# A change to a kernel

A Trainium2 kernel in Tile. Each change is traced through the code before it is run; then its result is given, and at the end why.

## The inputs

The reference program's inputs, by name, type and shape:

~~~text
x: float32 [4, 512, 256]
ctx_1024: float32 [4, 512, 256]
g_xattn: float32 [2]
g_ffn: float32 [2]
L0_xattn_wq: float32 [256, 256]
L0_xattn_bq: float32 [256]
L0_xattn_wk: float32 [256, 256]
L0_xattn_bk: float32 [256]
L0_xattn_wv: float32 [256, 256]
L0_xattn_bv: float32 [256]
L0_xattn_wo: float32 [256, 256]
L0_xattn_bo: float32 [256]
L0_xattn_pos_bias: float32 [512, 512]
L0_xattn_gamma: float32 [256]
L0_xattn_beta: float32 [256]
L0_xattn_w1: float32 [256, 1024]
L0_xattn_b1: float32 [1024]
L0_xattn_w2: float32 [1024, 256]
L0_xattn_b2: float32 [256]
L0_ffn_w_router: float32 [8, 256]
L0_ffn_w1_stack: float32 [8, 256, 256]
L0_ffn_w2_stack: float32 [8, 256, 256]
L0_ffn_ws1: float32 [512, 256]
L0_ffn_ws2: float32 [256, 512]
L1_xattn_Wq: float32 [256, 256]
L1_xattn_Wk: float32 [256, 256]
L1_xattn_Wv: float32 [256, 256]
L1_xattn_gru_wih: float32 [768, 256]
L1_xattn_gru_whh: float32 [768, 256]
L1_xattn_gru_bih: float32 [768]
L1_xattn_gru_bhh: float32 [768]
L1_xattn_slot_norm_w: float32 [256]
L1_xattn_input_norm_w: float32 [256]
L1_ffn_router_w: float32 [8, 256]
L1_ffn_gate_w: float32 [8, 256, 512]
L1_ffn_gate_b: float32 [8, 512]
L1_ffn_up_w: float32 [8, 256, 512]
L1_ffn_up_b: float32 [8, 512]
L1_ffn_down_w: float32 [8, 512, 256]
L1_ffn_down_b: float32 [8, 256]
~~~

## The kernel

This version passes the check below. Parts that the changes do not touch are left out, as marked.

~~~python
from contextlib import ExitStack
import concourse.bass as bass
import concourse.tile as tile
from concourse import mybir
from concourse.masks import make_identity
from concourse._compat import with_exitstack
FP = mybir.dt.float32
AF = mybir.ActivationFunctionType
ALU = mybir.AluOpType
AX = mybir.AxisListType
P = 128
B, T, D = 4, 512, 256
NT = T // P
ND = D // P
H = 1024
NH = H // P
E = 8
FS = 512
FF = 512
# ... lines 20 to 25 stand in the diff
    "bq": 2, "bk": 2, "b1": NH, "snw": 2, "inw": 2, "bih": 6, "bhh": 6,
    "gate_b": E * NFF, "up_b": E * NFF,
}
COL_AT = {}
_at = 0
for _k, _n in COL_VECS.items():
    COL_AT[_k] = _at
    _at += _n
COL_W = _at
@with_exitstack
def flamingo_kernel(
    ctx: ExitStack, tc: tile.TileContext,
    x, cx, rows, cols, wqkvo, pos_bias, w1, w2,
    router0, w1_stack, w2_stack, ws1, ws2,
    wqkv1, wih, whh,
    router1, gate_w, up_w, down_w, down_b, out,
):
# ... lines 43 to 49 stand in the diff
    ps_tok = ctx.enter_context(tc.tile_pool(name="ps_tok", bufs=2, space=PSUM))
    def mm_tile():
        return ps_mm.tile([P, T], FP, tag="mm", name="mm")
    def tr_tile():
        return ps_tr.tile([P, T], FP, tag="tr", name="tr")
    def tok_tile():
        return ps_tok.tile([P, 2, D], FP, tag="tok", name="tok")
    def chunked(w):
        return w.rearrange("(n p) f -> p n f", p=P)
    def load_w(name, *parts):
        n = sum(w.shape[0] // P for w in parts)
        f = parts[0].shape[1]
        t = wst.tile([P, n, f], FP, tag="w", name=name)
        at = 0
        for w in parts:
            k = w.shape[0] // P
            nc.sync.dma_start(out=t[:, at : at + k, :], in_=chunked(w))
            at += k
        return t
    xs, cs = [], []
    for b in range(B):
        xt = const.tile([P, NT, D], FP, tag=f"x{b}", name=f"x{b}")
        ct = const.tile([P, NT, D], FP, tag=f"c{b}", name=f"c{b}")
        xs.append(xt)
        cs.append(ct)
    def load_tokens(b):
        nc.sync.dma_start(out=xs[b], in_=chunked(x[b]))
        nc.sync.dma_start(out=cs[b], in_=chunked(cx[b]))
    load_tokens(0)
    row_t = const.tile([P, ROW_W], FP, tag="rows", name="row_t")
    nc.scalar.dma_start(out=row_t, in_=rows.partition_broadcast(P))
    col_t = const.tile([P, COL_W], FP, tag="cols", name="col_t")
    nc.scalar.dma_start(out=col_t, in_=cols)
    ident = const.tile([P, P], FP, tag="ident", name="ident")
    make_identity(nc, ident)
    ones = const.tile([P, P], FP, tag="ones", name="ones")
    nc.gpsimd.memset(ones, 1.0)
    mhalf = const.tile([P, NT], FP, tag="mhalf", name="mhalf")
    nc.gpsimd.memset(mhalf, -0.5)
    rev = const.tile([P, E], FP, tag="rev", name="rev")
    for e in range(E):
        nc.gpsimd.memset(rev[:, e : e + 1], float(E - e))
    def row(name):
        i = ROW_VECS.index(name) * D
        return row_t[:, i : i + D]
    def row_b(name, n=NT):
        return row(name).unsqueeze(1).to_broadcast([P, n, D])
    def col(name, i):
        j = COL_AT[name] + i
        return col_t[:, j : j + 1]
    tg = const.tile([P, 4], FP, tag="tg", name="tg")
    nc.scalar.activation(tg, row_t[:, ROW_W - 4 :], AF.Tanh)
    nbq = const.tile([P, ND], FP, tag="nbq", name="nbq")
    nc.vector.tensor_scalar(
        nbq, col_t[:, COL_AT["bq"] : COL_AT["bq"] + ND], -1.0, None, ALU.mult
    )
    brz = const.tile([P, 4], FP, tag="brz", name="brz")
    nc.vector.tensor_tensor(
# ... lines 108 to 113 stand in the diff
    wqkv1_t = const.tile([P, 3 * ND, D], FP, tag="wqkv1", name="wqkv1_t")
    flip = [0]
    def evac(dst, src):
        flip[0] ^= 1
        if flip[0]:
            nc.scalar.copy(dst, src)
        else:
            nc.vector.tensor_copy(dst, src)
    def rsqrt4(dst, src, mul, eps):
        ve = small.tile([P, NT], FP, tag="ve", name="ve")
        nc.vector.tensor_scalar(ve, src, mul, eps, ALU.mult, ALU.add)
        nc.gpsimd.tensor_tensor(dst, ve, mhalf, ALU.pow)
    def layernorm(dst, src):
        st = small.tile([P, NT, 6], FP, tag="st", name="st")
        mv = small.tile([P, NT, 2], FP, tag="mv", name="mv")
        for i in range(NT):
            nc.vector.bn_stats(st[:, i, :], src[:, i, :])
            nc.vector.bn_aggr(mv[:, i, :], st[:, i, :])
        rs = small.tile([P, NT], FP, tag="rs", name="rs")
        rsqrt4(rs, mv[:, :, 1], 1.0, 1e-5)
        for i in range(NT):
            nc.vector.tensor_scalar(
                dst[:, i, :], src[:, i, :], mv[:, i, 0:1], rs[:, i : i + 1],
                ALU.subtract, ALU.mult,
            )
    def transpose_tokens(dst, src):
        for c in range(ND):
            tp = tr_tile()
            for i in range(NT):
                nc.tensor.transpose(
                    tp[:, i * P : (i + 1) * P], src[:, i, c * P : (c + 1) * P], ident
                )
            evac(dst[:, c, :], tp)
    def project(acc, pairs):
        for k, (lhsT, rhs) in enumerate(pairs):
            nc.tensor.matmul(acc, lhsT, rhs, start=(k == 0), stop=(k == len(pairs) - 1))
    def feat(w, at, c):
# ... lines 151 to 206 stand in the diff
        wqkvo_t = ap.tile([P, 4 * ND, D], FP, tag="wqkvo", name="wqkvo_t")
        nc.sync.dma_start(out=wqkvo_t, in_=chunked(wqkvo))
        for b in range(1, B):
            load_tokens(b)
        ewT = ap.tile([P, NT, T], FP, tag="ewT", name="ewT")
        pw = ap.tile([P, NT, T], FP, tag="h1T", name="pw", bufs=2)
        nc.scalar.dma_start(out=pw, in_=chunked(pos_bias))
        w1_t = load_w("w1_t", w1)
        w2_t = load_w("w2_t", w2)
# ... lines 216 to 221 stand in the diff
                base=WIN - 1, channel_multiplier=1, pattern=[[P, NT], [-1, T]],
            )
            nc.gpsimd.affine_select(
                out=pw, in_=pw, compare_op=ALU.is_ge, fill=0.0,
                base=WIN - 1, channel_multiplier=-1, pattern=[[-P, NT], [1, T]],
            )
            nm = small.tile([P, NT], FP, tag="nm", name="nm")
            nc.vector.tensor_reduce(nm, pw, AX.X, ALU.max, negate=True)
            for i in range(NT):
                nc.scalar.activation(pw[:, i, :], pw[:, i, :], AF.Exp, bias=nm[:, i : i + 1])
            for j in range(NT):
                tp = tr_tile()
                for i in range(NT):
                    nc.tensor.transpose(
                        tp[:, i * P : (i + 1) * P], pw[:, i, j * P : (j + 1) * P], ident
                    )
                evac(ewT[:, j, :], tp)
        def wq(c, o):
            return feat(wqkvo_t, c, o)
        def wk(c, o):
            return feat(wqkvo_t, ND + c, o)
# ... lines 243 to 247 left out
        def a1(b):
            emb = ap.tile([P, NT, D], FP, tag="emb", name="emb", bufs=3)
            layernorm(emb, xs[b])
            nc.gpsimd.tensor_tensor(emb, emb, cs[b], ALU.add)
# ... lines 252 to 254 left out
            for o in range(ND):
                kp = mm_tile()
                project(kp, [(wk(c, o), embT[:, c, :]) for c in range(ND)])
                mk = small.tile([P, 1], FP, tag="mk", name="mk")
                nc.vector.tensor_reduce(mk, kp, AX.X, ALU.max)
                nc.vector.tensor_tensor(mk, mk, col("bk", o), ALU.add)
                nb = small.tile([P, 1], FP, tag="nb", name="nb")
                nc.vector.tensor_tensor(nb, col("bk", o), mk, ALU.subtract)
                nc.scalar.activation(ekT[:, o, :], kp, AF.Exp, bias=nb)
            enq = ap2.tile([P, ND, T], FP, tag="enq", name="enq")
            for o in range(ND):
                qp = mm_tile()
                project(qp, [(wq(c, o), embT[:, c, :]) for c in range(ND)])
                nc.scalar.activation(enq[:, o, :], qp, AF.Exp, bias=nbq[:, o : o + 1], scale=-1.0)
            ek = ap2.tile([P, NT, D], FP, tag="ek", name="ek")
            ekv = ap2.tile([P, NT, D], FP, tag="ekv", name="ekv")
            for g in range(NT // 2):
                two = slice(2 * g, 2 * g + 2)
                vp = tok_tile()
                for k in range(2):
                    project(
                        vp[:, k, :],
                        [(tokens(embT, c, 2 * g + k), wv(c)) for c in range(ND)],
                    )
                nc.vector.tensor_tensor(ekv[:, two, :], vp, row_b("bv", 2), ALU.add)
                tp = tr_tile()
# ... lines 281 to 290 left out
        def a2(b):
            emb, ek, ekv, enq = A[b]
            yT = ap.tile([P, ND, T], FP, tag="yT", name="yT")
            for o in range(ND):
                dp = mm_tile()
                project(dp, [(feat(ek, j, o), ewT[:, j, :]) for j in range(NT)])
                npm = mm_tile()
                project(npm, [(feat(ekv, j, o), ewT[:, j, :]) for j in range(NT)])
                t1 = ap2.tile([P, T], FP, tag="t1", name="t1")
                nc.vector.scalar_tensor_tensor(t1, enq[:, o, :], 1.0, dp, ALU.add, ALU.mult)
                nc.vector.reciprocal(t1, t1)
                nc.vector.tensor_tensor(yT[:, o, :], npm, t1, ALU.mult)
            for g in range(NT // 2):
                op = tok_tile()
                for k in range(2):
                    project(
                        op[:, k, :],
                        [(tokens(yT, c, 2 * g + k), wo(c)) for c in range(ND)],
                    )
                two = slice(2 * g, 2 * g + 2)
                nc.vector.tensor_tensor(emb[:, two, :], op, emb[:, two, :], ALU.add)
            layernorm(emb, emb)
            nc.gpsimd.tensor_tensor(emb, emb, row_b("gamma"), ALU.mult)
            nc.gpsimd.tensor_tensor(emb, emb, row_b("beta"), ALU.add)
            aT = ap2.tile([P, ND, T], FP, tag="aT", name="aT")
            transpose_tokens(aT, emb)
            nc.gpsimd.tensor_tensor(emb, emb, row_b("b2"), ALU.add)
            A[b] = [emb, aT]
        def a3(b):
            emb, aT = A.pop(b)
            halves = []
            for hh in range(2):
                h1T = ap.tile([P, NH // 2, T], FP, tag="h1T", name="h1T", bufs=2)
                halves.append(h1T)
                for f in range(NH // 2):
                    fc = hh * (NH // 2) + f
                    hp = mm_tile()
                    project(hp, [(feat(w1_t, c, fc), aT[:, c, :]) for c in range(ND)])
                    nc.scalar.activation(h1T[:, f, :], hp, AF.Relu, bias=col("b1", fc))
            for g in range(NT // 2):
                fp = tok_tile()
                for k in range(2):
                    project(
                        fp[:, k, :],
                        [
                            (tokens(halves[fc // 4], fc % 4, 2 * g + k), w2_t[:, fc, :])
                            for fc in range(NH)
                        ],
                    )
                two = slice(2 * g, 2 * g + 2)
                nc.vector.tensor_tensor(emb[:, two, :], fp, emb[:, two, :], ALU.add)
            layernorm(emb, emb)
            nc.gpsimd.tensor_tensor(emb, emb, row_b("gamma"), ALU.mult)
            nc.gpsimd.tensor_tensor(emb, emb, row_b("beta"), ALU.add)
            nc.vector.scalar_tensor_tensor(
                xs[b], emb, tg[:, 0:1], xs[b], ALU.mult, ALU.add
            )
        window()
        for s in range(B + 2):
            if s < B:
                a1(s)
            if 0 <= s - 1 < B:
# ... lines 353 to 363 stand in the diff
    with tc.tile_pool(name="b1", bufs=1) as bp1, tc.tile_pool(name="b2", bufs=2) as bp2:
        def relu2(dst, hp):
# ... lines 366 to 381 stand in the diff
                project(hp, [(feat(ws_t, c, f), xnT[:, c, :]) for c in range(ND)])
                relu2(hs[:, f, :], hp)
            for g in range(NT // 2):
                op = tok_tile()
                for k in range(2):
                    project(
                        op[:, k, :],
# ... lines 389 to 423 stand in the diff
        cp = st_c.enter_context(tc.tile_pool(name="c1", bufs=1))
        cp2 = st_c.enter_context(tc.tile_pool(name="c2", bufs=2))
        scale = float(D) ** -0.5
        hTs, kTs = [], []
        def c0(b):
            sq = cp2.tile([P, D], FP, tag="sqt", name="sqt")
            ss = small.tile([P, NT], FP, tag="ss", name="ss")
            for i in range(NT):
                nc.scalar.activation(sq, cs[b][:, i, :], AF.Square, accum_out=ss[:, i : i + 1])
            rs = small.tile([P, NT], FP, tag="rs", name="rs")
            rsqrt4(rs, ss, 1.0 / D, 1e-6)
            for i in range(NT):
                nc.vector.tensor_scalar(
                    cs[b][:, i, :], cs[b][:, i, :], rs[:, i : i + 1], None, ALU.mult
                )
            pT = cp.tile([P, ND, T], FP, tag="pT", name="pT")
            for c in range(ND):
                tp = tr_tile()
                for i in range(NT):
                    nc.tensor.transpose(
                        tp[:, i * P : (i + 1) * P], cs[b][:, i, c * P : (c + 1) * P], ident
                    )
                nc.vector.tensor_scalar(pT[:, c, :], tp, col("inw", c), None, ALU.mult)
            kT = cp.tile([P, ND, T], FP, tag=f"kT{b}", name=f"kT{b}")
            for o in range(ND):
                kp = mm_tile()
                project(kp, [(feat(wqkv1_t, ND + c, o), pT[:, c, :]) for c in range(ND)])
                evac(kT[:, o, :], kp)
            for g in range(NT // 2):
                vp = tok_tile()
                for k in range(2):
                    project(
                        vp[:, k, :],
                        [
                            (tokens(pT, c, 2 * g + k), wqkv1_t[:, 2 * ND + c, :])
# ... lines 459 to 461 left out
                evac(cs[b][:, 2 * g : 2 * g + 2, :], vp)
            kTs.append(kT)
        def c0s(b):
            s0 = cp.tile([P, NT, D], FP, tag="u", name="s0")
            layernorm(s0, xs[b])
            hT = cp.tile([P, ND, T], FP, tag=f"hT{b}", name=f"hT{b}")
            transpose_tokens(hT, s0)
            hTs.append(hT)
        C = {}
        def c1(b):
# ... lines 472 to 474 left out
            sp = tok_tile().rearrange("p a b -> p (a b)")[:, :NT]
            for i in range(NT):
                project(
                    sp[:, i : i + 1], [(tokens(sq, c, i), ones[:, 0:1]) for c in range(ND)]
                )
            rs = small.tile([P, NT], FP, tag="rs", name="rs")
            rsqrt4(rs, sp, 1.0 / D, 1e-6)
            dg = cp2.tile([P, NT, P], FP, tag="dg", name="dg")
            bp = tr_tile()
            for i in range(NT):
                nc.vector.tensor_scalar(dg[:, i, :], ident, rs[:, i : i + 1], None, ALU.mult)
# ... lines 486 to 498 left out
            ex = cp2.tile([P, NT, T], FP, tag="ex", name="ex")
            vs = cp2.tile([P, NT, D + 1], FP, tag="vs", name="vs")
            for j in range(NT):
# ... lines 502 to 511 left out
                nc.vector.tensor_scalar(
                    vs[:, j, 0:D], v[:, j, :], vs[:, j, D : D + 1], None, ALU.mult
                )
            u = cp.tile([P, NT, D], FP, tag="u", name="u")
            for i in range(NT):
                up = tok_tile().rearrange("p a b -> p (a b)")[:, : D + 1]
                project(up, [(tokens(ex, j, i), vs[:, j, :]) for j in range(NT)])
                rd = small.tile([P, 1], FP, tag="rd", name="rd")
                nc.vector.tensor_scalar(rd, up[:, D : D + 1], 1e-6, None, ALU.add)
                nc.vector.reciprocal(rd, rd)
                nc.vector.tensor_scalar(u[:, i, :], up[:, 0:D], rd, None, ALU.mult)
# ... lines 523 to 525 left out
        def c2(b, last):
            hT, uT = hTs[b], C.pop(b)
# ... lines 528 to 530 left out
            for g in range(4):
                gp = mm_tile()
                project(gp, [(feat(w, c, g), a) for w, c, a in xg + hg])
                nc.scalar.activation(rz[:, g, :], gp, AF.Sigmoid, bias=brz[:, g : g + 1])
            news = []
            for o in range(ND):
                hp = mm_tile()
                project(hp, [(feat(w, c, 4 + o), a) for w, c, a in hg])
                xp = mm_tile()
                project(xp, [(feat(w, c, 4 + o), a) for w, c, a in xg])
                n = cp2.tile([P, T], FP, tag="n", name="n")
                nc.vector.scalar_tensor_tensor(
                    n, hp, col("bhh", 4 + o), rz[:, o, :], ALU.add, ALU.mult
                )
                nc.vector.tensor_tensor(n, xp, n, ALU.add)
                nc.scalar.activation(n, n, AF.Tanh, bias=col("bih", 4 + o))
                news.append(n)
            for o in range(ND):
                h, n, z = hT[:, o, :], news[o], rz[:, 2 + o, :]
                nc.gpsimd.tensor_tensor(h, h, n, ALU.subtract)
                nc.gpsimd.tensor_tensor(h, h, z, ALU.mult)
                nc.vector.tensor_tensor(h, h, n, ALU.add)
            if last:
                for g in range(NT // 2):
                    tp = tr_tile()
                    for k in range(2):
                        for c in range(ND):
                            nc.tensor.transpose(
                                tp[:, k * D + c * P : k * D + (c + 1) * P],
                                tokens(hT, c, 2 * g + k), ident,
                            )
                    dst = xs[b][:, 2 * g : 2 * g + 2, :].rearrange("p a b -> p (a b)")
                    nc.vector.scalar_tensor_tensor(
                        dst, tp, tg[:, 1:2], dst, ALU.mult, ALU.add
                    )
        for b in range(B):
            c0(b)
        for b in range(B):
            c0s(b)
        steps = [(it, b) for it in range(ITERS) for b in range(B)]
        for s in range(len(steps) + 1):
            if s < len(steps):
                c1(steps[s][1])
# ... lines 574 to 600 stand in the diff
            for g in range(NT // 2):
                op = tok_tile()
                for k in range(2):
                    i = 2 * g + k
                    nc.tensor.matmul(
# ... lines 606 to 661 stand in the diff
    from concourse.bass_utils import run_bass_kernel_spmd
    a = {k: np.asarray(v) for k, v in inputs.items()}
    x0 = {k[len("L0_xattn_") :]: v for k, v in a.items() if k.startswith("L0_xattn_")}
    x1 = {k[len("L1_xattn_") :]: v for k, v in a.items() if k.startswith("L1_xattn_")}
    def chunks(v):
        return v.reshape(-1, P).T
    col_src = {
        "bq": x0["bq"], "bk": x0["bk"], "b1": x0["b1"],
        "snw": x1["slot_norm_w"], "inw": x1["input_norm_w"],
        "bih": x1["gru_bih"], "bhh": x1["gru_bhh"],
        "gate_b": a["L1_ffn_gate_b"], "up_b": a["L1_ffn_up_b"],
    }
    arrays = {
        "x": a["x"],
        "cx": a["ctx_1024"],
        "rows": np.concatenate([x0[n] for n in ROW_VECS] + [a["g_xattn"], a["g_ffn"]]),
        "cols": np.concatenate([chunks(col_src[n]) for n in COL_VECS], axis=1),
        "wqkvo": np.concatenate([x0[n] for n in ("wq", "wk", "wv", "wo")], axis=0),
# ... lines 680 to 683 left out
        "w1_stack": a["L0_ffn_w1_stack"].transpose(0, 2, 1).reshape(E * D, D),
        "w2_stack": a["L0_ffn_w2_stack"].transpose(0, 2, 1).reshape(E * D, D),
        "ws1": a["L0_ffn_ws1"].T,
        "ws2": a["L0_ffn_ws2"].T,
        "wqkv1": np.concatenate([x1[n].T for n in ("Wq", "Wk", "Wv")], axis=0),
# ... lines 689 to 691 left out
        "gate_w": a["L1_ffn_gate_w"],
        "up_w": a["L1_ffn_up_w"],
        "down_w": a["L1_ffn_down_w"],
# ... lines 695 to 698 left out
    args = [
        nc.dram_tensor(k, v.shape, mybir.dt.from_np(v.dtype), kind="ExternalInput").ap()
        for k, v in arrays.items()
    ]
    args.append(nc.dram_tensor("out", (B, T, D), FP, kind="ExternalOutput").ap())
# ... lines 704 to 707 left out
~~~

## The check

Each version is built for the chip and then run in the instruction-level simulator with its race detector on. The run must end, and the outputs must be finite and agree with the reference within bounds. A version can fail by a data race, a semaphore race, a deadlock, NaN or inf, wrong values, a read of memory that it has not written, or a refusal by the build. The simulator fills memory that was never written with NaN and refuses most reads of bytes that still belong to an earlier tile. Tile gives a tile its slot at its first write; tiles of one tag take their slots in the order in which the code first writes them, while other ready work may be reordered; a deadlock over slots is found when the kernel is built.

## Change 1, to the kernel above

~~~diff
--- before.py
+++ after.py
@@ -20,6 +20,13 @@
 NFF = FF // P
 WIN = 64
 ITERS = 3
+N = B * T
+BLK = 256
+KB = BLK // P
+CAP = N
+NBLK = (2 * N - E) // BLK + E
+ROWS = E * CAP + BLK
+I32 = mybir.dt.int32
 ROW_VECS = ["bv", "bo", "gamma", "beta", "b2"]
 ROW_W = len(ROW_VECS) * D + 4
 COL_VECS = {
@@ -43,7 +50,7 @@
     nc = tc.nc
     PSUM = bass.MemoryType.PSUM
     const = ctx.enter_context(tc.tile_pool(name="const", bufs=1))
-    wst = ctx.enter_context(tc.tile_pool(name="wst", bufs=6))
+    wst = ctx.enter_context(tc.tile_pool(name="wst", bufs=5))
     small = ctx.enter_context(tc.tile_pool(name="small", bufs=4))
     ps_mm = ctx.enter_context(tc.tile_pool(name="ps_mm", bufs=4, space=PSUM))
     ps_tr = ctx.enter_context(tc.tile_pool(name="ps_tr", bufs=2, space=PSUM))
@@ -108,6 +115,30 @@
         brz, col_t[:, COL_AT["bih"] : COL_AT["bih"] + 4],
         col_t[:, COL_AT["bhh"] : COL_AT["bhh"] + 4], ALU.add,
     )
+    tri = const.tile([P, P], FP, tag="tri", name="tri")
+    nc.gpsimd.memset(tri, 1.0)
+    nc.gpsimd.affine_select(
+        out=tri, in_=tri, compare_op=ALU.is_gt, fill=0.0,
+        base=0, channel_multiplier=-1, pattern=[[1, P]],
+    )
+    def iota(name, pattern, shape):
+        t = const.tile(shape, FP, tag=name, name=name)
+        nc.gpsimd.iota(t, pattern, channel_multiplier=0, allow_small_or_imprecise_dtypes=True)
+        return t
+    region = iota("region", [[CAP, E]], [P, E])
+    full = iota("full", [[0, E], [BLK, E]], [P, E, E])
+    slot = iota("slot", [[1, NBLK], [0, E]], [P, NBLK, E])
+    upto = const.tile([P, E, E], FP, tag="upto", name="upto")
+    nc.gpsimd.memset(upto, 1.0)
+    nc.gpsimd.affine_select(
+        out=upto, in_=upto, compare_op=ALU.is_ge, fill=0.0,
+        base=0, channel_multiplier=0, pattern=[[1, E], [-1, E]],
+    )
+    dram = ctx.enter_context(tc.tile_pool(name="dram", bufs=1, space=bass.MemoryType.DRAM))
+    zero = const.tile([P, D], FP, tag="zero", name="zero")
+    nc.gpsimd.memset(zero, 0.0)
+    sorted_x = dram.tile([ROWS, D], FP, tag="sorted_x", name="sorted_x")
+    sorted_y = dram.tile([NBLK * BLK, D], FP, tag="sorted_y", name="sorted_y")
     rw0 = const.tile([P, ND, E], FP, tag="rw0", name="rw0")
     rw1 = const.tile([P, ND, E], FP, tag="rw1", name="rw1")
     db = const.tile([E, D], FP, tag="db", name="db")
@@ -151,56 +182,219 @@
         return w[:, at, c * P : (c + 1) * P]
     def tokens(aT, c, i):
         return aT[:, c, i * P : (i + 1) * P]
-    def route(xnT, rw, norm_eps):
-        lp = tok_tile().rearrange("p a b -> p (a b)")[:, : NT * E]
-        for i in range(NT):
-            project(
-                lp[:, i * E : (i + 1) * E],
-                [(tokens(xnT, c, i), rw[:, c, :]) for c in range(ND)],
-            )
-        shape = [P, NT, E]
-        def s8(tag):
-            return small.tile(shape, FP, tag=tag, name=tag, bufs=2)
-        def s1(tag):
-            return small.tile([P, NT], FP, tag=tag, name=tag, bufs=2)
-        def bc(a):
-            return a.unsqueeze(2).to_broadcast(shape)
-        def pick(src, mx, tag):
-            cand = s8(tag + "c")
-            nc.vector.tensor_tensor(cand, src, bc(mx), ALU.is_equal)
+    class Experts:
+        def __init__(self, name, rw, norm_eps):
+            self.name, self.rw, self.norm_eps = name, rw, norm_eps
+            self.xs, self.ys = sorted_x, sorted_y
+            self.base = const.tile([P, E], FP, tag=f"{name}base", name=f"{name}base")
+            nc.vector.tensor_copy(self.base, region)
+            self.row, self.w, self.hots, self.back = [], [], [], []
+        def route(self, xn, xnT):
+            lp = tok_tile().rearrange("p a b -> p (a b)")[:, : NT * E]
+            for i in range(NT):
+                project(
+                    lp[:, i * E : (i + 1) * E],
+                    [(tokens(xnT, c, i), self.rw[:, c, :]) for c in range(ND)],
+                )
+            shape = [P, NT, E]
+            def s8(tag):
+                return small.tile(shape, FP, tag=tag, name=tag, bufs=2)
+            def s1(tag):
+                return small.tile([P, NT], FP, tag=tag, name=tag, bufs=2)
+            def bc(a):
+                return a.unsqueeze(2).to_broadcast(shape)
+            def pick(hot, src, mx, tag):
+                cand = s8(tag + "c")
+                nc.vector.tensor_tensor(cand, src, bc(mx), ALU.is_equal)
+                nc.vector.tensor_tensor(
+                    cand, cand, rev.unsqueeze(1).to_broadcast(shape), ALU.mult
+                )
+                best = s1(tag + "b")
+                nc.vector.tensor_reduce(best, cand, AX.X, ALU.max)
+                nc.vector.tensor_tensor(hot, cand, bc(best), ALU.is_equal)
+            lg = s8("lg")
+            nc.vector.tensor_copy(lg.rearrange("p a b -> p (a b)"), lp)
+            m1 = s1("m1")
+            nc.vector.tensor_reduce(m1, lg, AX.X, ALU.max)
+            hots = const.tile(
+                [P, 2, NT, E], FP, tag=f"hots{len(self.row)}", name=f"hots{len(self.row)}"
+            )
+            pick(hots[:, 0], lg, m1, "p1")
+            rest = s8("rest")
+            nc.vector.scalar_tensor_tensor(rest, hots[:, 0], -3.0e38, lg, ALU.mult, ALU.add)
+            m2 = s1("m2")
+            nc.vector.tensor_reduce(m2, rest, AX.X, ALU.max)
+            pick(hots[:, 1], rest, m2, "p2")
+            both = small.tile([P, NT + 1, E], FP, tag="both", name="both", bufs=2)
+            nc.gpsimd.memset(both[:, NT, :], 0.0)
+            nc.vector.tensor_tensor(both[:, :NT, :], hots[:, 0], hots[:, 1], ALU.add)
+            pp = tok_tile().rearrange("p a b -> p (a b)")[:, : (NT + 1) * E]
+            flat = both.rearrange("p a b -> p (a b)")
+            nc.tensor.matmul(pp, tri, flat, start=True, stop=False)
+            for i in range(1, NT + 1):
+                nc.tensor.matmul(
+                    pp[:, i * E :], ones, flat[:, : (NT + 1 - i) * E],
+                    start=False, stop=(i == NT),
+                )
+            rows_at = small.tile([P, NT + 1, E], FP, tag="rows_at", name="rows_at", bufs=2)
             nc.vector.tensor_tensor(
-                cand, cand, rev.unsqueeze(1).to_broadcast(shape), ALU.mult
-            )
-            best = s1(tag + "b")
-            nc.vector.tensor_reduce(best, cand, AX.X, ALU.max)
-            hot = s8(tag + "h")
-            nc.vector.tensor_tensor(hot, cand, bc(best), ALU.is_equal)
-            return hot
-        lg = s8("lg")
-        nc.vector.tensor_copy(lg.rearrange("p a b -> p (a b)"), lp)
-        m1 = s1("m1")
-        nc.vector.tensor_reduce(m1, lg, AX.X, ALU.max)
-        ex = s8("ex")
-        nc.vector.tensor_tensor(ex, lg, bc(m1), ALU.subtract)
-        nc.scalar.activation(ex, ex, AF.Exp)
-        hot1 = pick(lg, m1, "p1")
-        rest = s8("rest")
-        nc.vector.scalar_tensor_tensor(rest, hot1, -3.0e38, lg, ALU.mult, ALU.add)
-        m2 = s1("m2")
-        nc.vector.tensor_reduce(m2, rest, AX.X, ALU.max)
-        hot2 = pick(rest, m2, "p2")
-        nc.vector.tensor_tensor(hot1, hot1, hot2, ALU.add)
-        nc.vector.tensor_tensor(hot1, hot1, ex, ALU.mult)
-        den = s1("den")
-        nc.vector.tensor_reduce(den, hot1, AX.X, ALU.add)
-        if norm_eps:
-            total = s1("total")
-            nc.vector.tensor_reduce(total, ex, AX.X, ALU.add)
-            nc.vector.scalar_tensor_tensor(den, total, norm_eps, den, ALU.mult, ALU.add)
-        nc.vector.reciprocal(den, den)
-        wt = small.tile(shape, FP, tag="wt", name="wt", bufs=5)
-        nc.vector.tensor_tensor(wt, hot1, bc(den), ALU.mult)
-        return wt
+                rows_at, pp.rearrange("p (a b) -> p a b", b=E),
+                self.base.unsqueeze(1).to_broadcast([P, NT + 1, E]), ALU.add,
+            )
+            nc.vector.tensor_copy(self.base, rows_at[:, NT, :])
+            mine = small.tile([P, 2, NT, E], FP, tag="mine", name="mine", bufs=2)
+            for k in range(2):
+                nc.vector.tensor_tensor(
+                    mine[:, k], hots[:, k], rows_at[:, :NT, :], ALU.mult
+                )
+            at = small.tile([P, 2 * NT], I32, tag="at", name="at", bufs=2)
+            row = const.tile(
+                [P, 2 * NT], FP, tag=f"row{len(self.row)}", name=f"row{len(self.row)}"
+            )
+            nc.vector.tensor_reduce(
+                row, mine.rearrange("p k a b -> p (k a) b"), AX.X, ALU.add
+            )
+            nc.vector.tensor_copy(at, row)
+            for i in range(NT):
+                for k in range(2):
+                    q = k * NT + i
+                    ins = nc.gpsimd.indirect_dma_start(
+                        out=self.xs[:, :],
+                        out_offset=bass.IndirectOffsetOnAxis(ap=at[:, q : q + 1], axis=0),
+                        in_=xn[:, i, :], in_offset=None,
+                    )
+                    tc.declare_no_dep(
+                        ins.ins, group=self.name, reason="rows of other tokens"
+                    )
+                    tc.add_to_no_dep_group(self.name, ins.ins)
+            self.row.append(row)
+            e2 = s1("e2")
+            nc.vector.tensor_tensor(e2, m2, m1, ALU.subtract)
+            nc.scalar.activation(e2, e2, AF.Exp)
+            den = s1("den")
+            nc.vector.tensor_scalar(den, e2, 1.0, None, ALU.add)
+            if self.norm_eps:
+                ex = s8("ex")
+                nc.vector.tensor_tensor(ex, lg, bc(m1), ALU.subtract)
+                nc.scalar.activation(ex, ex, AF.Exp)
+                total = s1("total")
+                nc.vector.tensor_reduce(total, ex, AX.X, ALU.add)
+                nc.vector.scalar_tensor_tensor(
+                    den, total, self.norm_eps, den, ALU.mult, ALU.add
+                )
+            w = const.tile(
+                [P, 2, NT], FP, tag=f"w{len(self.w)}", name=f"w{len(self.w)}"
+            )
+            nc.vector.reciprocal(w[:, 0, :], den)
+            nc.vector.tensor_tensor(w[:, 1, :], e2, w[:, 0, :], ALU.mult)
+            self.w.append(w)
+            self.hots.append(hots)
+        def blocks(self):
+            n = small.tile([P, E], FP, tag="n", name="n")
+            nc.vector.tensor_tensor(n, self.base, region, ALU.subtract)
+            def s88(name):
+                return small.tile([P, E, E], FP, tag="s88", name=name)
+            def s23(name):
+                return small.tile([P, NBLK, E], FP, tag="s23", name=name, bufs=2)
+            def row23(name):
+                return small.tile([P, NBLK], FP, tag=name, name=name, bufs=1)
+            more = s88("more")
+            nc.vector.tensor_tensor(
+                more, n.unsqueeze(2).to_broadcast([P, E, E]), full, ALU.is_gt
+            )
+            count = small.tile([P, E], FP, tag="count", name="count")
+            nc.vector.tensor_reduce(count, more, AX.X, ALU.add)
+            before = s88("before")
+            nc.vector.tensor_tensor(
+                before, count.unsqueeze(1).to_broadcast([P, E, E]), upto, ALU.mult
+            )
+            ends = small.tile([P, E], FP, tag="ends", name="ends")
+            nc.vector.tensor_reduce(ends, before, AX.X, ALU.add)
+            past = s23("past")
+            nc.vector.tensor_tensor(
+                past, slot, ends.unsqueeze(1).to_broadcast([P, NBLK, E]), ALU.is_ge
+            )
+            who = row23("who")
+            nc.vector.tensor_reduce(who, past, AX.X, ALU.add)
+            gone = s23("gone")
+            nc.vector.tensor_tensor(
+                gone, past, count.unsqueeze(1).to_broadcast([P, NBLK, E]), ALU.mult
+            )
+            start = row23("start")
+            nc.vector.tensor_reduce(start, gone, AX.X, ALU.add)
+            nc.vector.tensor_tensor(start, slot[:, :, 0], start, ALU.subtract)
+            nc.vector.tensor_scalar(start, start, float(BLK), None, ALU.mult)
+            nc.vector.scalar_tensor_tensor(start, who, float(CAP), start, ALU.mult, ALU.add)
+            tab = const.tile([P, 2, NBLK], I32, tag="tab", name="tab")
+            nc.vector.tensor_scalar(tab[:, 0, :], who, float(E - 1), None, ALU.min)
+            nc.vector.tensor_scalar(tab[:, 1, :], start, float(ROWS - BLK), None, ALU.min)
+            self.tab = tab
+            shift = small.tile([P, E], FP, tag="shift", name="shift")
+            nc.vector.tensor_tensor(shift, ends, count, ALU.subtract)
+            nc.vector.scalar_tensor_tensor(
+                shift, shift, float(BLK), region, ALU.mult, ALU.subtract
+            )
+            for b in range(B):
+                shape = [P, 2 * NT, E]
+                by = small.tile(shape, FP, tag="by", name="by", bufs=2)
+                nc.vector.tensor_tensor(
+                    by, self.hots[b].rearrange("p k a b -> p (k a) b"),
+                    shift.unsqueeze(1).to_broadcast(shape), ALU.mult,
+                )
+                off = small.tile([P, 2 * NT], FP, tag="off", name="off", bufs=2)
+                nc.vector.tensor_reduce(off, by, AX.X, ALU.add)
+                back = const.tile([P, 2 * NT], I32, tag=f"back{b}", name=f"back{b}")
+                nc.vector.tensor_tensor(back, off, self.row[b], ALU.add)
+                self.back.append(back)
+        def block(self, s):
+            sp = [mybir.EngineType.SP]
+            why = "a sum of eight zeros and ones, bounded by min"
+            e = nc.values_load(
+                self.tab[0:1, 0, s : s + 1], engines=sp, min_val=0, max_val=E - 1,
+                skip_runtime_bounds_check_because=why,
+            )
+            at = nc.values_load(
+                self.tab[0:1, 1, s : s + 1], engines=sp, min_val=0, max_val=ROWS - BLK,
+                skip_runtime_bounds_check_because="a region's start, bounded by min",
+            )
+            return e, at
+        def rows(self, t, at):
+            return t[bass.ds(at, BLK), :].rearrange("(p k) d -> p k d", k=KB)
+        def load(self, pool, at):
+            xb = pool.tile([P, KB, D], FP, tag="xb", name="xb")
+            nc.sync.dma_start(out=xb, in_=self.rows(self.xs, at))
+            tp = tr_tile()
+            for c in range(ND):
+                for k in range(KB):
+                    at_c = c * BLK + k * P
+                    nc.tensor.transpose(
+                        tp[:, at_c : at_c + P], xb[:, k, c * P : (c + 1) * P], ident
+                    )
+            xT = pool.tile([P, ND, BLK], FP, tag="xT", name="xT")
+            evac(xT.rearrange("p c t -> p (c t)"), tp)
+            return xT
+        def store(self, pool, s, op):
+            yb = pool.tile([P, KB, D], FP, tag="yb", name="yb")
+            evac(yb, op)
+            nc.sync.dma_start(out=self.rows(self.ys, s * BLK), in_=yb)
+        def gather(self, pool, b, i, k):
+            y = pool.tile([P, D], FP, tag=f"got{k}", name=f"got{k}")
+            q = k * NT + i
+            nc.gpsimd.indirect_dma_start(
+                out=y, out_offset=None, in_=self.ys[:, :],
+                in_offset=bass.IndirectOffsetOnAxis(ap=self.back[b][:, q : q + 1], axis=0),
+            )
+            return y
+        def combine(self, pool, acc, b):
+            for i in range(NT):
+                for k in range(2):
+                    y = self.gather(pool, b, i, k)
+                    nc.vector.scalar_tensor_tensor(
+                        acc[:, i, :], y, self.w[b][:, k, i : i + 1], acc[:, i, :],
+                        ALU.mult, ALU.add,
+                    )
+    moe0 = Experts("moe0", rw0, 0.0)
+    moe1 = Experts("moe1", rw1, 1e-9)
     with ExitStack() as st_a:
         ap = st_a.enter_context(tc.tile_pool(name="a1", bufs=1))
         ap2 = st_a.enter_context(tc.tile_pool(name="a2", bufs=2))
@@ -216,6 +410,18 @@
         ws_t = load_w("ws_t", ws1)
         ws2_t = load_w("ws2_t", ws2)
         nc.sync.dma_start(out=rw0, in_=chunked(router0))
+        for e in range(E):
+            for h in range(0, CAP, 1024):
+                nc.sync.dma_start(
+                    out=sorted_x[e * CAP + h : e * CAP + h + 1024, :].rearrange(
+                        "(p k) d -> p k d", p=P
+                    ),
+                    in_=zero.unsqueeze(1).to_broadcast([P, 1024 // P, D]),
+                )
+        nc.sync.dma_start(
+            out=sorted_x[E * CAP :, :].rearrange("(p k) d -> p k d", p=P),
+            in_=zero.unsqueeze(1).to_broadcast([P, BLK // P, D]),
+        )
         def window():
             nc.gpsimd.affine_select(
                 out=pw, in_=pw, compare_op=ALU.is_ge, fill=0.0,
@@ -353,11 +559,6 @@
                 a2(s - 1)
             if 0 <= s - 2 < B:
                 a3(s - 2)
-    rows_half = (E // 2) * D
-    w1s = [load_w("w1s0", w1_stack[0:rows_half, :])]
-    w2s = [load_w("w2s0", w2_stack[0:rows_half, :])]
-    w1s.append(load_w("w1s1", w1_stack[rows_half : 2 * rows_half, :]))
-    w2s.append(load_w("w2s1", w2_stack[rows_half : 2 * rows_half, :]))
     nc.sync.dma_start(out=wqkv1_t, in_=chunked(wqkv1))
     nc.sync.dma_start(out=rw1, in_=chunked(router1))
     nc.sync.dma_start(out=db, in_=down_b)
@@ -366,16 +567,17 @@
             r = bp2.tile([P, T], FP, tag="relu", name="relu")
             nc.scalar.activation(r, hp, AF.Relu)
             nc.vector.tensor_tensor(dst, hp, r, ALU.mult)
-        Bst = {}
+        xnTs, accs = [], []
         def b1(b):
             xn = bp2.tile([P, NT, D], FP, tag="xn", name="xn")
             layernorm(xn, xs[b])
-            xnT = bp2.tile([P, ND, T], FP, tag="xnT", name="xnT")
+            xnT = bp1.tile([P, ND, T], FP, tag=f"xnT{b}", name=f"xnT{b}")
             transpose_tokens(xnT, xn)
-            Bst[b] = (xnT, route(xnT, rw0, 0.0))
-        def b2(b):
-            xnT, wt = Bst.pop(b)
-            acc = bp2.tile([P, NT, D], FP, tag="acc", name="acc")
+            moe0.route(xn, xnT)
+            xnTs.append(xnT)
+        def shared(b):
+            xnT = xnTs[b]
+            acc = bp1.tile([P, NT, D], FP, tag=f"acc{b}", name=f"acc{b}")
             hs = bp2.tile([P, FS // P, T], FP, tag="hs", name="hs")
             for f in range(FS // P):
                 hp = mm_tile()
@@ -389,35 +591,41 @@
                         [(tokens(hs, f, 2 * g + k), ws2_t[:, f, :]) for f in range(FS // P)],
                     )
                 nc.scalar.copy(acc[:, 2 * g : 2 * g + 2, :], op)
-            for e in range(E):
-                wa, wb, at = w1s[e // 4], w2s[e // 4], (e % 4) * ND
-                he = bp2.tile([P, ND, T], FP, tag="he", name="he")
-                for f in range(ND):
-                    hp = mm_tile()
-                    project(hp, [(feat(wa, at + c, f), xnT[:, c, :]) for c in range(ND)])
-                    relu2(he[:, f, :], hp)
-                for g in range(NT // 2):
-                    op = tok_tile()
-                    for k in range(2):
-                        i = 2 * g + k
-                        project(
-                            op[:, k, :],
-                            [(tokens(he, f, i), wb[:, at + f, :]) for f in range(ND)],
-                        )
-                    for k in range(2):
-                        i = 2 * g + k
-                        nc.vector.scalar_tensor_tensor(
-                            acc[:, i, :], op[:, k, :], wt[:, i, e : e + 1], acc[:, i, :],
-                            ALU.mult, ALU.add,
-                        )
+            accs.append(acc)
+        def expert0(s):
+            e, at = moe0.block(s)
+            w = wst.tile([P, 2 * ND, D], FP, tag="w", name="w0")
+            for h, src in enumerate((w1_stack, w2_stack)):
+                nc.sync.dma_start(
+                    out=w[:, h * ND : (h + 1) * ND, :],
+                    in_=chunked(src[bass.ds(e * D, D), :]),
+                )
+            xT = moe0.load(bp2, at)
+            he = bp2.tile([P, ND, BLK], FP, tag="he", name="he")
+            hp = mm_tile().rearrange("p (f t) -> p f t", f=ND)
+            for f in range(ND):
+                project(hp[:, f, :], [(feat(w, c, f), xT[:, c, :]) for c in range(ND)])
+            relu2(he.rearrange("p f t -> p (f t)"), hp.rearrange("p f t -> p (f t)"))
+            op = tok_tile()
+            for k in range(KB):
+                project(
+                    op[:, k, :], [(tokens(he, f, k), w[:, ND + f, :]) for f in range(ND)]
+                )
+            moe0.store(bp2, s, op)
+        def finish0(b):
+            moe0.combine(bp2, accs[b], b)
             nc.vector.scalar_tensor_tensor(
-                xs[b], acc, tg[:, 2:3], xs[b], ALU.mult, ALU.add
-            )
-        for s in range(B + 1):
-            if s < B:
-                b1(s)
-            if s >= 1:
-                b2(s - 1)
+                xs[b], accs[b], tg[:, 2:3], xs[b], ALU.mult, ALU.add
+            )
+        for b in range(B):
+            b1(b)
+        moe0.blocks()
+        for b in range(B):
+            shared(b)
+        for s in range(NBLK):
+            expert0(s)
+        for b in range(B):
+            finish0(b)
     wih_t = load_w("wih_t", wih)
     whh_t = load_w("whh_t", whh)
     with ExitStack() as st_c:
@@ -574,27 +782,30 @@
             if s >= 1:
                 it, b = steps[s - 1]
                 c2(b, it == ITERS - 1)
-    def load_expert(e):
-        w = load_w("gu", gate_w[e], up_w[e])
-        if e % 2 == 0:
-            downs[e // 2] = load_w("down", down_w[e], down_w[e + 1])
-        return w
-    downs, gu = {}, {}
-    gu[0] = load_expert(0)
-    gu[1] = load_expert(1)
     with ExitStack() as st_d:
         dp1 = st_d.enter_context(tc.tile_pool(name="d1", bufs=1))
         dp2 = st_d.enter_context(tc.tile_pool(name="d2", bufs=2))
-        xnTs, wts, accs = [], [], []
+        accs1 = []
+        gate_r = gate_w.rearrange("e d f -> (e d) f")
+        up_r = up_w.rearrange("e d f -> (e d) f")
+        down_r = down_w.rearrange("e f d -> (e f) d")
         def d0(b):
             xn = dp2.tile([P, NT, D], FP, tag="xn", name="xn")
             layernorm(xn, xs[b])
-            xnT = dp1.tile([P, ND, T], FP, tag=f"xnT{b}", name=f"xnT{b}")
+            xnT = dp2.tile([P, ND, T], FP, tag="xnT", name="xnT")
             transpose_tokens(xnT, xn)
-            wt = route(xnT, rw1, 1e-9)
+            moe1.route(xn, xnT)
+            hots, w = moe1.hots[b], moe1.w[b]
+            wt = dp2.tile([P, 2, NT, E], FP, tag="wt", name="wt")
+            for k in range(2):
+                nc.vector.tensor_tensor(
+                    wt[:, k], hots[:, k],
+                    w[:, k, :].unsqueeze(2).to_broadcast([P, NT, E]), ALU.mult,
+                )
+            nc.vector.tensor_tensor(wt[:, 0], wt[:, 0], wt[:, 1], ALU.add)
             tp = tr_tile()
             for i in range(NT):
-                nc.tensor.transpose(tp[:E, i * P : (i + 1) * P], wt[:, i, :], ident)
+                nc.tensor.transpose(tp[:E, i * P : (i + 1) * P], wt[:, 0, i, :], ident)
             wT = dp2.tile([E, T], FP, tag="wT", name="wT")
             nc.scalar.copy(wT, tp[:E, :])
             acc = dp1.tile([P, NT, D], FP, tag=f"acc{b}", name=f"acc{b}")
@@ -606,56 +817,53 @@
                         op[:, k, :], wT[:, i * P : (i + 1) * P], db, start=True, stop=True
                     )
                 nc.scalar.copy(acc[:, 2 * g : 2 * g + 2, :], op)
-            xnTs.append(xnT)
-            wts.append(wt)
-            accs.append(acc)
-        D_h = {}
-        def d1(e, b):
-            xnT, w = xnTs[b], gu[e]
-            h = dp2.tile([P, NFF, T], FP, tag="h", name="h")
+            accs1.append(acc)
+        def expert1(s):
+            e, at = moe1.block(s)
+            gu = wst.tile([P, 2 * ND, FF], FP, tag="w", name="gu")
+            dn = dp2.tile([P, NFF, D], FP, tag="dn", name="dn", bufs=3)
+            bias = dp2.tile([P, 2, NFF], FP, tag="bias", name="bias", bufs=3)
+            for h, src in enumerate((gate_r, up_r)):
+                nc.sync.dma_start(
+                    out=gu[:, h * ND : (h + 1) * ND, :],
+                    in_=chunked(src[bass.ds(e * D, D), :]),
+                )
+            nc.sync.dma_start(out=dn, in_=chunked(down_r[bass.ds(e * FF, FF), :]))
+            for h, n in enumerate(("gate_b", "up_b")):
+                nc.sync.dma_start(
+                    out=bias[:, h, :], in_=cols[:, bass.ds(e * NFF + COL_AT[n], NFF)]
+                )
+            xT = moe1.load(dp2, at)
+            h = dp2.tile([P, NFF, BLK], FP, tag="h", name="h")
             for f in range(NFF):
-                gp = mm_tile()
-                project(gp, [(feat(w, c, f), xnT[:, c, :]) for c in range(ND)])
-                up = mm_tile()
-                project(up, [(feat(w, ND + c, f), xnT[:, c, :]) for c in range(ND)])
-                s = dp2.tile([P, T], FP, tag="s", name="s")
-                nc.scalar.activation(s, gp, AF.Silu, bias=col("gate_b", e * NFF + f))
+                hp = mm_tile().rearrange("p (h t) -> p h t", h=2)
+                for g in range(2):
+                    project(
+                        hp[:, g, :],
+                        [(feat(gu, g * ND + c, f), xT[:, c, :]) for c in range(ND)],
+                    )
+                sl = dp2.tile([P, BLK], FP, tag="s", name="s")
+                nc.scalar.activation(sl, hp[:, 0, :], AF.Silu, bias=bias[:, 0, f : f + 1])
                 nc.vector.scalar_tensor_tensor(
-                    h[:, f, :], up, col("up_b", e * NFF + f), s, ALU.add, ALU.mult
-                )
-            D_h[e, b] = h
-        def d2(e, b):
-            h, acc, wt = D_h.pop((e, b)), accs[b], wts[b]
-            wd, at = downs[e // 2], (e % 2) * NFF
-            for g in range(NT // 2):
-                op = tok_tile()
-                for k in range(2):
-                    project(
-                        op[:, k, :],
-                        [(tokens(h, f, 2 * g + k), wd[:, at + f, :]) for f in range(NFF)],
-                    )
-                for k in range(2):
-                    i = 2 * g + k
-                    nc.vector.scalar_tensor_tensor(
-                        acc[:, i, :], op[:, k, :], wt[:, i, e : e + 1], acc[:, i, :],
-                        ALU.mult, ALU.add,
-                    )
-            if e == E - 1:
-                nc.vector.scalar_tensor_tensor(
-                    xs[b], acc, tg[:, 3:4], xs[b], ALU.mult, ALU.add
-                )
-                nc.sync.dma_start(out=chunked(out[b]), in_=xs[b])
+                    h[:, f, :], hp[:, 1, :], bias[:, 1, f : f + 1], sl, ALU.add, ALU.mult
+                )
+            op = tok_tile()
+            for k in range(KB):
+                project(op[:, k, :], [(tokens(h, f, k), dn[:, f, :]) for f in range(NFF)])
+            moe1.store(dp2, s, op)
+        def finish1(b):
+            moe1.combine(dp2, accs1[b], b)
+            nc.vector.scalar_tensor_tensor(
+                xs[b], accs1[b], tg[:, 3:4], xs[b], ALU.mult, ALU.add
+            )
+            nc.sync.dma_start(out=chunked(out[b]), in_=xs[b])
         for b in range(B):
             d0(b)
-        steps = [(e, b) for e in range(E) for b in range(B)]
-        for s in range(len(steps) + 1):
-            if s < len(steps):
-                e, b = steps[s]
-                d1(e, b)
-                if b == 1 and 1 <= e and e + 1 < E:
-                    gu[e + 1] = load_expert(e + 1)
-            if s >= 1:
-                d2(*steps[s - 1])
+        moe1.blocks()
+        for s in range(NBLK):
+            expert1(s)
+        for b in range(B):
+            finish1(b)
 def kernel(**inputs):
     import numpy as np
     import concourse.bacc as bacc
~~~

### Trace

1. Hunks in order.
- Constants: `N`=2048, `BLK`=256, `KB`=2, `CAP`=2048, `NBLK`=(4096-8)//256+8=23, `ROWS`=16640.
- `wst` goes from 6 bufs to 5.
- New const tiles `tri`, `region`, `full`, `slot`, `upto`, `zero`; DRAM tiles `sorted_x` [16640,256] and `sorted_y` [5888,256].
- `route` becomes class `Experts`: scatter, block table, block load/store, gather, combine. Const tags `hots*`, `row*`, `w*`, `back*`, `tab` serve both instances.
- Zero fills of `sorted_x` on SP.
- Phase B: the half stacks are removed; `xnT{b}`, `acc{b}` are in `b1`; `expert0` loads weights at a runtime index.
- Phase D: the same shape, with `gu`, `dn`, `bias` per block.

2. Constants on the chip. `tri` keeps 1 where i-p>0. As lhsT, it gives out[i] the sum over p<i, an exclusive prefix. `full[e,j]`=256j and `slot[s,e]`=s. `upto[e,j]`=1 for j<=e. Every integer stays at or below about 22000, exact in fp32.

3. Ranks in PSUM. `pp` is 5*8=40 columns of one 2 KiB bank. The `start=True` matmul writes all 40, so every bit is set. Then i=1 writes columns 8..39 from flat 0..31; i=2 writes 16..39 from 0..23; i=4 writes 32..39 from 0..7. Group a gets the totals of groups 0..a-1. Column group 4 is zero from `memset(both[:, NT, :], 0.0)` plus all totals, the right new `base`. Inputs are 0 and 1, so fp32 sums are exact.

4. Selection. Could a tie give two hots? `cand` is eq times `rev` (8..1), all distinct, and `best` is positive, so one hot per pick. The second pick works on `rest` with the first at about -3e38. Each token hits an expert at most once, so n_e<=2048=`CAP` and no region overflows. The first expert's weight is 1/den and the second's e2/den; den is 1+e2, plus eps*total for `moe1`. This equals the removed formula.

5. Scatter indices. `row[:, k*NT+i]` sums hot*rows_at over E, that is region+rank. `q = k*NT+i` matches `"p k a b -> p (k a) b"`. Rows are unique within and across all 32 scatters, so the duplicate-index warning does not apply. `at` is int32, copied from an exact fp32 value.

6. Block table. `more[e,j]`=n_e>256j, so count=ceil(n_e/256), at most 8. `ends` is the inclusive prefix. First trip s=0: who is the number of leading empty experts, gone=0, start=who*2048. Middle example, counts 2 each, s=7: ends=2,4,6,8.., who=3, gone=6, start=3*2048+256. Trip s=22 beyond a total of 16: who=8, clipped to 7; start=8*2048+6*256, clipped to 16384. That tail is 256 rows and zero-filled. The sum of ceilings is at most 23, so no block is missed.

7. Uninitialised rows? The fills cover e*2048+{0,1024}, 1024 rows each, for e=0..7, plus `sorted_x[E * CAP :, :]`, 256 rows. All 16640 rows are written. In `moe1` the padding rows may hold the first layer's tokens, finite and never gathered. `sorted_y` is stored for s=0..22, all 5888 rows. `back` = (ends-count)*256 - region + region + rank, at most 5887.

8. Block layout. `xb[p,k]` holds block row 2p+k. The transpose puts it at xT position k*128+p. The output for `tokens(he, f, k)` lands at partition p, slice k, and the store uses the same `(p k)` view. Rows agree. `he` and `hp` are [P,2,256]=512 columns, equal to `relu` [P,T]. The two groups in one `hp` bank run one after another; the second `start` clears only the bits of a finished group, whose data remains (Trainium skill, PSUM).

9. Weights. `bass.ds(e*D, D)` of `w1_stack` gives two chunks, and `w[:, ND+f]` the w2 chunks. Phase D: `gu` [P,4,512], up at ND+c; `dn` [P,4,256]; bias columns e*4+COL_AT, last 7*4+4=32, inside `gate_b` and `up_b`. Bias [P,1] operands are SBUF fp32. Each DVE op has at most one PSUM tensor input. GpSimd touches no PSUM: the gathers and scatters run between SBUF and DRAM.

10. Shared const tags with one buffer. Does `moe1`'s `hots0` deadlock? `moe0`'s last reader is `blocks`; `w0` and `back0` end in `finish0`; `tab` ends at the `values_load` of s=22. All stand in code before `d0`, and none of them needs a `moe1` result. The bases have separate tags, `moe0base` and `moe1base`, each copied from `region`.

11. `wst` with 5 slots. w1_t, w2_t, ws_t, ws2_t take four. `w0` at s=0 takes the fifth; s=1 needs a slot, and w1_t is freed after `a3(3)`, which does not depend on experts. ws_t is freed after `shared(3)`, before the experts in code. Later wih_t and whh_t take freed slots. No cycle.

12. Space. Const grows by tri 512, region 32, full 256, slot 736, upto 256, zero 1024, bases 64, hots 1024, row/w/back 384, tab 192: 4480. Small goes from about 4224 to 8128. Together +8384 against -8192 from `wst`, a net of about 192 bytes. Phase B pools: 32768+4096+8192+16384+16384+4096=81920, beside about 100 KB of permanent tiles, below 208 KiB. Phase C grows only by that 192; its full total cannot be formed.

13. Scatter ordering. Does `declare_no_dep(ins.ins, group=self.name...)` lose a needed edge? The group is named per instance, so the edges between scatters of one layer go, and step 5 shows disjoint rows. The zero fills and block loads are never added to the group. A scatter names `self.xs[:, :]`, so its recorded range covers every fill and load. DMAs through different queues are not ordered by issue, so a block load needs the completion of all 32 scatters. Whether the history keeps every group member once a later full-range write arrives is builder behaviour not printed. The same holds for `moe1` scatters after `moe0` loads. The printed lines show an exemption limited to the group, and the residual risk stays there.

14. Gather and stores. `in_=self.ys[:, :]` spans all stores, none of them in a group, so each gather follows every store. `moe1` stores follow `moe0` gathers the same way.

15. Runtime values. `values_load` reads int32 `tab[0:1, ...]` on SP only, and every DMA using `e` or `at` is on `nc.sync`. Bounds: at<=16384, and 16384+256=16640 holds. Register lifetime over 23 blocks cannot be settled from these lines, though the values are used only within their block.

16. Weighing. Arithmetic, bounds, layouts, initialisation, slots and operand legality close. The riskiest new access is the block load from `sorted_x` after 32 mutually exempt scatters, closed by `add_to_no_dep_group(self.name, ins.ins)` naming only scatters and by the full-range `out=self.xs[:, :]`. If that record is lossy, a data race would come first; space in phase C is a smaller risk. The forecast is a pass.

Verdict before the run: it passes the check (chance of passing: 72 in 100).

### Result

The version passed the check.

## Why change 1 passed

A near version produced NaN or inf:

~~~text
NonfiniteError: sorted_x_125 has 13568 nan elements, 20.703125%
~~~

From that version to this one (the hunks that bear on the fault; 6 others are left out):

~~~diff
--- before.py
+++ after.py
@@ -136,6 +136,8 @@
     )
     dram = ctx.enter_context(tc.tile_pool(name="dram", bufs=1, space=bass.MemoryType.DRAM))
+    zero = const.tile([P, D], FP, tag="zero", name="zero")
+    nc.gpsimd.memset(zero, 0.0)
     sorted_x = dram.tile([ROWS, D], FP, tag="sorted_x", name="sorted_x")
-    sorted_y = dram.tile([ROWS, D], FP, tag="sorted_y", name="sorted_y")
+    sorted_y = dram.tile([NBLK * BLK, D], FP, tag="sorted_y", name="sorted_y")
     rw0 = const.tile([P, ND, E], FP, tag="rw0", name="rw0")
     rw1 = const.tile([P, ND, E], FP, tag="rw1", name="rw1")
@@ -328,4 +330,21 @@
             nc.vector.tensor_scalar(tab[:, 1, :], start, float(ROWS - BLK), None, ALU.min)
             self.tab = tab
+            shift = small.tile([P, E], FP, tag="shift", name="shift")
+            nc.vector.tensor_tensor(shift, ends, count, ALU.subtract)
+            nc.vector.scalar_tensor_tensor(
+                shift, shift, float(BLK), region, ALU.mult, ALU.subtract
+            )
+            for b in range(B):
+                shape = [P, 2 * NT, E]
+                by = small.tile(shape, FP, tag="by", name="by", bufs=2)
+                nc.vector.tensor_tensor(
+                    by, self.hots[b].rearrange("p k a b -> p (k a) b"),
+                    shift.unsqueeze(1).to_broadcast(shape), ALU.mult,
+                )
+                off = small.tile([P, 2 * NT], FP, tag="off", name="off", bufs=2)
+                nc.vector.tensor_reduce(off, by, AX.X, ALU.add)
+                back = const.tile([P, 2 * NT], I32, tag=f"back{b}", name=f"back{b}")
+                nc.vector.tensor_tensor(back, off, self.row[b], ALU.add)
+                self.back.append(back)
         def block(self, s):
             sp = [mybir.EngineType.SP]
@@ -355,8 +374,8 @@
             evac(xT.rearrange("p c t -> p (c t)"), tp)
             return xT
-        def store(self, pool, at, op):
+        def store(self, pool, s, op):
             yb = pool.tile([P, KB, D], FP, tag="yb", name="yb")
             evac(yb, op)
-            nc.sync.dma_start(out=self.rows(self.ys, at), in_=yb)
+            nc.sync.dma_start(out=self.rows(self.ys, s * BLK), in_=yb)
         def gather(self, pool, b, i, k):
             y = pool.tile([P, D], FP, tag=f"got{k}", name=f"got{k}")
@@ -364,5 +383,5 @@
             nc.gpsimd.indirect_dma_start(
                 out=y, out_offset=None, in_=self.ys[:, :],
-                in_offset=bass.IndirectOffsetOnAxis(ap=self.at[b][:, q : q + 1], axis=0),
+                in_offset=bass.IndirectOffsetOnAxis(ap=self.back[b][:, q : q + 1], axis=0),
             )
             return y
@@ -392,4 +411,16 @@
         ws2_t = load_w("ws2_t", ws2)
         nc.sync.dma_start(out=rw0, in_=chunked(router0))
+        for e in range(E):
+            for h in range(0, CAP, 1024):
+                nc.sync.dma_start(
+                    out=sorted_x[e * CAP + h : e * CAP + h + 1024, :].rearrange(
+                        "(p k) d -> p k d", p=P
+                    ),
+                    in_=zero.unsqueeze(1).to_broadcast([P, 1024 // P, D]),
+                )
+        nc.sync.dma_start(
+            out=sorted_x[E * CAP :, :].rearrange("(p k) d -> p k d", p=P),
+            in_=zero.unsqueeze(1).to_broadcast([P, BLK // P, D]),
+        )
         def window():
             nc.gpsimd.affine_select(
~~~

The easiest place to break was the padding of a partly filled block. `expert0` and `expert1` always load `BLK` rows from `sorted_x`, while the scatters write only the rows that hold tokens. The zero fills cover two pieces of 1024 rows in each of 8 regions, and `sorted_x[E * CAP :, :]` covers the last 256: 16640 rows, all of `ROWS`.

The near version lacked `zero` and those fills. Its message reports 13568 NaN elements, 20.703125% of 65536, which is one block of 256 by 256. 13568/256 is 53 rows, so likely one block load held 53 rows that no scatter had written. The deciding rule comes from the check: memory never written holds NaN.

The same diff shrinks `sorted_y` to `NBLK * BLK` = 5888 rows. The 23 stores at `s * BLK` write all of them before a gather names `self.ys[:, :]`, and `back` moves each token's row into that packing. The near version's 16640-row `sorted_y` would have stayed partly unwritten; the message stops at `sorted_x`.

Rows stay distinct through the `tri` and `ones` ranks, which is why exempting the scatters from each other is sound.

On a chip. No chip run of this version is shown, and a pass in the simulator leaves that open.

The trace in hindsight. The forecast was right. Step 7 decided it: it counted all 16640 rows of `sorted_x` filled, the exact gap of the near version, and all 5888 rows of `sorted_y` stored. Step 6 supports it with the clipped start 16384 and the zero-filled tail.



Step 16 ranked the exempt scatters as the main risk instead of the padding. Steps 13 and 15 rested on unprinted builder behaviour, the dependency history and register lifetimes. The pass settles the dependency history for the simulator only. It also settles phase C's space, whose total step 12 could not form.

To carry over. When a dense computation becomes a scatter into fixed-size blocks read back whole, count the rows written before the first block load, padding and clipped tail included. Do the same for the rows of the result buffer that the gather's indices name.
